# A change to a kernel

A Trainium2 kernel in raw Bass. Each change is traced through the code before it is run; then its result is given, and at the end why.

## The inputs

From the reference program:

~~~python
kernel_name = 'mk_flamingo_gated_d1_seqx_r8_33a254'
~~~

The reference program's inputs, by name, type and shape:

~~~text
x: float32 [16, 128, 256]
ctx_2048: float32 [16, 128, 256]
g_xattn: float32 [1]
g_ffn: float32 [1]
L0_xattn_ssm_kernel: float32 [16, 256]
L0_xattn_D: float32 [16]
L0_ffn_Wg: float32 [256, 8]
L0_ffn_W1: float32 [8, 256, 352]
L0_ffn_W3: float32 [8, 256, 352]
L0_ffn_W2: float32 [8, 352, 256]
L0_ffn_sw1: float32 [256, 352]
L0_ffn_sw3: float32 [256, 352]
L0_ffn_sw2: float32 [352, 256]
~~~

## The kernel

This version passes the check below. Parts that the changes do not touch are left out, as marked.

~~~python
from contextlib import ExitStack
import concourse.bass as bass
from concourse import mybir
F32 = mybir.dt.float32
F32R = mybir.dt.float32r
I32 = mybir.dt.int32
ALU = mybir.AluOpType
ACT = mybir.ActivationFunctionType
AX_X = mybir.AxisListType.X
P = 128
B, CH, L = 16, 128, 256
DH = 8
H = CH // DH
BLK = L // P
NG = 4
GB = B // NG
PL = BLK * GB
NPL = 36
KVH = NPL * PL
QPL = 12
CW = QPL * PL
E, HID, CAP = 8, 352, B * CH // 8
KPAD = L + P - 1
HC = (0, 128, HID - 128)
AGAIN = 2 * 128 - HC[2]
GUW, DW = 2 * 2 * HID, 3 * L
ROW = L + 2
EPS = 1e-5
UNITS = H // 2
CONV = NG * UNITS
XRING, BRING = 3, 3
F0_SLOT = 17
OUT_OF_RANGE = 4096.0
SHARED_USES = 31
SLOTS = F0_SLOT + SHARED_USES
SPLIT_SLOTS = {0: 12, 1: 18}
WIDE_USES = CONV + 2 - F0_SLOT
SGS = 3
LAG = 2
PRODS = 3
POOL_UNITS = (1, 3, 5)
def by_pool(s):
    return s % UNITS in POOL_UNITS
def pool_slots(s):
    return sum(by_pool(k) for k in range(s + 1))
def wait_products(eng, s, by_dve, by_gpsimd):
    if by_pool(s):
        eng.wait_ge(by_gpsimd, pool_slots(s))
    else:
        eng.wait_ge(by_dve, s + 1 - pool_slots(s))
STEPS = {
# ... lines 52 to 55 left out
PREPARING = ("ln1_stats", "ln1_scale", "ln1_apply", "turn_q")
def due(step, s):
    g, late = divmod(s - STEPS[step], UNITS)
    g += 1 if step in PREPARING else -1
    low = 1 if step in PREPARING else 0
    return g if late == 0 and low <= g < NG else -1
def kv_due(s):
    g, u = divmod(s, UNITS)
    return (g + 1, u // 2) if u % 2 == 0 and g + 1 < NG else (-1, 0)
def transposing_uses():
    uses = [("q", 0, 0), ("q", 0, 1)]
    for s in range(SLOTS):
        for what, step, parts in (("r", "residual", 2), ("q", "turn_q", 2), ("xT", "turn_xT", 2),
                                  ("logits", "logits", 1), ("pos", "places", 1)):
            if due(step, s) >= 0:
                uses += [(what, due(step, s), k) for k in range(parts)]
    uses += [("xe", e, 0) for e in range(E)]
    return uses
TP = transposing_uses()
TP_AT = {use: n for n, use in enumerate(TP)}
BY_ACT = {"q": True, "xT": False, "xe": False, "r": False, "logits": False, "pos": False}
def feed_forward_uses():
    uses = []
    for n in range(16):
        uses += [("gu", n, 0), ("gu", n, 1)]
        if n > 0:
            uses += [("y", n - 1, 0)]
        uses += [("gu", n, 2)]
    return uses + [("y", 15, 0)]
FU = feed_forward_uses()
FU_AT = {use: n for n, use in enumerate(FU)}
GU_SEQ = [use for use in FU if use[0] == "gu"]
GU_NUM = {use: n for n, use in enumerate(GU_SEQ)}
def rounding_due(n):
    if n == len(FU) - 1:
        return len(GU_SEQ) - 1
    return GU_NUM[FU[n]] - 1 if FU[n][0] == "gu" else -1
def weight_set(blk):
    return max(0, blk - 7)
def build(nc, x, ctxt, kpad, skip_d, g_x, g_f, wg, w1, w3, w2, sw1, sw3, sw2, out):
    xd = nc.dram_tensor("xd_scratch", (E * CAP, ROW), F32, kind="Internal").ap()
    base = nc.dram_tensor("base_scratch", (B * CH, L), F32, kind="Internal").ap()
    out_rows = out.rearrange("b c l -> (b c) l")
    with ExitStack() as ctx:
        def sb(name, shape, dt=F32):
            return ctx.enter_context(nc.sbuf_tensor(name, shape, dt))
        def sem(name):
            return ctx.enter_context(nc.semaphore(name))
# ... lines 104 to 106 left out
        kv = sb("kv", [P, 2, H * KVH])
# ... lines 108 to 116 left out
        wgh = sb("wgh", [P, 2, E], F32R)
        wgl = sb("wgl", [P, 2, E], F32R)
        w_gu = sb("w_gu", [P, GUW])
        w_d = sb("w_d", [P, DW])
        wh_gu = sb("wh_gu", [P, 2, GUW], F32R)
        wl_gu = sb("wl_gu", [P, 2, GUW], F32R)
        wh_d = sb("wh_d", [P, 2, DW], F32R)
        wl_d = sb("wl_d", [P, 2, DW], F32R)
        sg = sb("sg", [P, SGS, 256])
        hTh = sb("hTh", [P, 2, 3, 256], F32R)
        hTl = sb("hTl", [P, 2, 3, 256], F32R)
        stats = sb("stats", [P, GB, 6])
        mv = sb("mv", [P, GB, 2])
        veps = sb("veps", [P, GB])
# ... lines 131 to 158 left out
        after, o = kv[:, 0, :], 0
        xe = after[:, o:o + XRING * 2 * ROW].rearrange("p (i t n) -> p i t n", i=XRING, t=2)
        o += XRING * 2 * ROW
        bg = after[:, o:o + BRING * 2 * L].rearrange("p (i t n) -> p i t n", i=BRING, t=2)
        o += BRING * 2 * L
        fin = after[:, o:o + 4 * L].rearrange("p (i t n) -> p i t n", i=2, t=2)
        w_gu2, w_d2 = kv[:, 1, 0:GUW], kv[:, 1, GUW:GUW + DW]
        tok = sb("tok", [P, E, 2], I32)
        tv = sb("tv", [P, 2])
        z = [ctx.enter_context(nc.psum_tensor(f"z{i}", [P, 2, 512], F32)) for i in range(2)]
        fb = [ctx.enter_context(nc.psum_tensor(f"fb{i}", [P, 512], F32)) for i in range(2)]
        tp = [ctx.enter_context(nc.psum_tensor(f"tp{i}", [P, 512], F32)) for i in range(2)]
# ... lines 171 to 173 left out
        toep_in = [sem(f"toep_in{k}") for k in range(4)]
        small_in = sem("small_in")
        weights_in = [sem(f"weights_in{w}") for w in range(2)]
        wg_high = sem("wg_high")
        wg_low = sem("wg_low")
        w_high = sem("w_high")
        w_low_dve = sem("w_low_dve")
        w_low_pool = sem("w_low_pool")
        xd_zeroed = sem("xd_zeroed")
        pool_consts = sem("pool_consts")
        dve_consts = sem("dve_consts")
# ... lines 185 to 202 left out
        f_ready = sem("f_ready")
        silu_done = sem("silu_done")
        x_high = sem("x_high")
        h_high = sem("h_high")
        h_low = sem("h_low")
        f_free = sem("f_free")
        shifted = sem("shifted")
        exp_done = sem("exp_done")
# ... lines 211 to 222 left out
        def view(t, off, dims, parts=P):
            a = t[:]
            row = a.ap[0][0]
            return bass.AP(a.tensor, a.offset + off, [[row, parts], *dims])
        def tp_wait(eng, n):
            if n >= 2:
                by_act = BY_ACT[TP[n - 2][0]]
                count = sum(BY_ACT[TP[k][0]] == by_act for k in range(n - 1))
                eng.wait_ge(tp_free_act if by_act else tp_free_dve, count)
        def f_bank(n):
            if n < WIDE_USES:
                return fb[n % 2][:, :], n - 2
            m = n - WIDE_USES + WIDE_USES % 2
            k = m % 6
            bank = fb[k][:, :] if k < 2 else z[(k - 2) // 2][:, k % 2, :]
            if m < 2:
                return bank, n - 2
            return bank, (n - 6 if m >= 6 else None)
        def plain(ap):
            return ap.bitcast(F32)
        def as_loaded(w):
            if w >= 2 and w % 2 == 0:
                return w_gu2, w_d2, weights_in[1], 64 * (w // 2)
            return w_gu[:, :], w_d[:, :], weights_in[0], 64 * ((w + 1) // 2 + 1)
        def turned(n):
            return sum(use[0] in ("xT", "xe") for use in TP[:n + 1])
        def wait_high(eng, w, part):
            eng.wait_ge(w_high, 2 * w + part + 1)
        def weights_split(eng, w):
            eng.wait_ge(w_low_dve, 2 * w + 2)
            eng.wait_ge(w_low_pool, w + 1)
        norms = [("ln1", 0)]
        for s in range(SLOTS):
            norms += [(what, due(what + "_stats", s)) for what in ("ln1", "ln2") if due(what + "_stats", s) >= 0]
        NORM_AT = {what: n for n, what in enumerate(norms)}
        def norm_read(eng, n):
            what, g = norms[n]
            eng.wait_ge(xn_done if what == "ln1" else xrow_done, g + 1)
        def load_rows(sp, e):
            if e == 0:
                for i in range(2):
                    sp.wait_ge(scattered[i], 16 * B // 2)
            if e >= XRING:
                sp.wait_ge(tp_ready, TP_AT[("xe", e - XRING, 0)] + 1)
                sp.wait_ge(tok_done, e - XRING + 1)
                sp.wait_ge(f_free, FU_AT[("y", 8 + e - XRING, 0)] + 1)
            sp.dma_start(xe[:, e % XRING, :, :],
                         xd[e * CAP:(e + 1) * CAP, :].rearrange("(t p) n -> p t n", p=P)).then_inc(xe_in[e % XRING], 16)
        def kv_planes(g, c, o, a, dims_kv, dims_ct):
            return (view(kv, (g % 2) * H * KVH + 4 * c * KVH + o, [[KVH, 4], *dims_kv]),
                    view(ct, (g % 2) * H * CW + 4 * c * CW + a, [[CW, 4], *dims_ct]))
        def kv_products(eng, g, c, first, done):
            n = 4 - first
            dst, left = kv_planes(g, c, 64 * first, 0, [[64, n], [1, 64]], [[0, n], [1, 64]])
            _, right = kv_planes(g, c, 0, PL * first, [], [[PL, n], [1, 64]])
            eng.tensor_tensor(dst, left, right, ALU.mult)
            dst, left = kv_planes(g, c, 256, 0, [[1, 32]], [[1, 32]])
            _, right = kv_planes(g, c, 0, 32, [], [[1, 32]])
            eng.tensor_tensor(dst, left, right, ALU.mult).then_inc(done, 1)
        def kv_place_free(eng, g):
            eng.wait_ge(ctx_in[g], 16)
            if g >= 2:
                eng.wait_ge(z_ready, UNITS * (g - 1))
# ... lines 286 to 289 left out
            def mul(o, zo, qo, od, zd, qd):
                return eng.tensor_tensor(view(prod, p0 + o, [[512, 2], *od]), view(src, zc + zo, [[stride, 2], *zd]),
                                         view(qr, q0 + qo, [[CW, 2], *qd]), ALU.mult)
# ... lines 293 to 299 left out
        def _(sp):
            def load_ctx(g):
                if g >= 2:
                    sp.wait_ge(kv_pool, 4 * (g - 2) + 3)
                    sp.wait_ge(kv_square, 4 * (g - 2) + 3)
                    if g == 2:
                        sp.wait_ge(kv_dve, 1)
                sp.dma_start(ct[:, g % 2, :], ctxt[g]).then_inc(ctx_in[g], 16)
            def load_x(g):
                sp.dma_start(x_sb[:, GB * g:GB * (g + 1), :],
                             x[GB * g:GB * (g + 1)].rearrange("b c l -> c b l")).then_inc(x_in[g], 16)
            def load_toeplitz(k):
                src = bass.AP(kpad.tensor, kpad.offset + 4 * k * KPAD, [[1, P], [KPAD, 4], [1, L]])
                sp.dma_start(toep[:, 4 * k:4 * k + 4, :], src).then_inc(toep_in[k], 16)
            def load_weights(w):
                if w == 2:
                    sp.wait_ge(z_ready, CONV)
                elif w >= 1:
                    weights_split(sp, max(0, w - 2))
                a1, a3, a2 = (sw1, sw3, sw2) if w == 0 else (w1[w - 1], w3[w - 1], w2[w - 1])
                gu, down, done, _ = as_loaded(w)
                for m, a in ((0, a1), (1, a3)):
                    sp.dma_start(gu[:, m * 2 * HID:(m + 1) * 2 * HID].rearrange("p (k n) -> p k n", k=2),
                                 a.rearrange("(k p) n -> p k n", p=P)).then_inc(done, 16)
                sp.dma_start(down[:, 0:2 * L].rearrange("p (k n) -> p k n", k=2),
                             a2[0:256, :].rearrange("(k p) n -> p k n", p=P)).then_inc(done, 16)
                sp.dma_start(down[AGAIN:P, 2 * L:3 * L], a2[256:HID, :]).then_inc(done, 16)
            sp.dma_start(ct[:, 0, 0:4 * CW], ctxt[0, :, 0:4 * CW]).then_inc(ctx_first, 16)
            load_toeplitz(0)
            load_x(0)
# ... lines 330 to 336 left out
            load_ctx(1)
            load_x(1)
            load_weights(0)
            load_x(2)
            load_x(3)
            load_ctx(2)
            sp.wait_ge(dve_consts, 5)
            xd_flat = xd.rearrange("(p q r) n -> q p (r n)", p=P, q=4)
            for k in range(4):
                sp.dma_start(xd_flat[k], zeros).then_inc(xd_zeroed, 16)
            load_ctx(3)
            load_weights(1)
            load_weights(3)
            for n in range(8):
                sp.wait_ge(f_free, FU_AT[("y", n, 0)] + 1)
                for dst in (out, base.rearrange("(b c) l -> b c l", c=CH)):
                    sp.dma_start(dst[2 * n:2 * n + 2].rearrange("b c l -> c b l"),
# ... lines 354 to 356 left out
                if n == 6:
                    for e in range(2):
                        load_rows(sp, e)
            for e in range(2, E):
                load_rows(sp, e)
                if e + 2 <= E:
                    load_weights(e + 2)
            for i in range(2):
                sp.wait_ge(stored[i], 16 * 2 * (E // 2))
        @block.gpsimd
        def _(pool):
            linked = [0]
            def chain(ins):
                linked[0] += 1
                ins.then_inc(plink, 1)
                pool.wait_ge(plink, linked[0])
            def scale_and_bias(n):
                pool.wait_ge(stats_done, n + 1)
                if n >= 1:
                    norm_read(pool, n - 1)
                chain(pool.tensor_tensor(rstd[:, :], veps[:, :], mhalf[:, :], ALU.pow))
                pool.tensor_tensor(nbias[:, :], mneg[:, :], rstd[:, :], ALU.mult).then_inc(rstd_done, 1)
# ... lines 379 to 382 left out
            pool.affine_select(out=anti[:, :], in_=anti[:, :], compare_op=ALU.not_equal, fill=1.0, base=1 - P,
                               pattern=[[1, P]], channel_multiplier=1).then_inc(pool_consts, 1)
            pool.wait_ge(dve_consts, 5)
            kv_place_free(pool, 0)
            kv_products(pool, 0, 1, 1, kv_pool)
# ... lines 388 to 390 left out
            pool.affine_select(out=tri[:, :], in_=ones[:, :], compare_op=ALU.is_ge, fill=0.0, base=-1,
                               pattern=[[1, P]], channel_multiplier=-1).then_inc(pool_consts, 1)
            pool.iota(ebase[:, :, :], pattern=[[0, GB], [CAP, E]], base=0, channel_multiplier=0,
                      allow_small_or_imprecise_dtypes=True).then_inc(pool_consts, 1)
            pool.iota(prio[:, :, :], pattern=[[0, GB], [-1, E]], base=E, channel_multiplier=0,
                      allow_small_or_imprecise_dtypes=True).then_inc(pool_consts, 1)
            def split_up(w):
                wait_high(pool, w, 0)
                up = slice(2 * HID, 4 * HID)
                pool.tensor_tensor(wl_gu[:, w % 2, up], as_loaded(w)[0][:, up], plain(wh_gu[:, w % 2, up]),
                                   ALU.subtract).then_inc(w_low_pool, 1)
            for s in range(SLOTS):
                for what in ("ln1", "ln2"):
# ... lines 404 to 416 left out
                if s == CONV:
                    pool.wait_ge(z_ready, CONV)
                    pool.memset(bg[:, :, :, :], 0.0).then_inc(pool_consts, 1)
                    pool.memset(w_d2[0:AGAIN, 2 * L:3 * L], 0.0).then_inc(pool_consts, 1)
                g = due("scatter", s)
                if g >= 0:
                    if g == 0:
# ... lines 424 to 439 left out
            def gather(e):
                pool.wait_ge(tok_done, e + 1)
                if e == 0:
                    pool.wait_ge(base_stored, 16 * 16)
                    pool.wait_ge(pool_consts, 7)
                if e >= BRING:
                    pool.wait_ge(f_free, FU_AT[("y", 8 + e - BRING, 0)] + 1)
                for t in range(2):
                    pool.indirect_dma_start(
                        out=bg[:, e % BRING, t, :], out_offset=None, in_=base,
                        in_offset=bass.IndirectOffsetOnAxis(ap=tok[:, e, t:t + 1], axis=0),
                        bounds_check=B * CH - 1, oob_is_err=False).then_inc(gathered[e % BRING], 16)
# ... lines 452 to 465 left out
        def _(act):
            def normalise(n, dst, free):
                what, g = norms[n]
                act.wait_ge(rstd_done, n + 1)
                free()
                for b in range(GB):
                    last = act.activation(dst(b), x_sb[:, GB * g + b, :], ACT.Identity,
                                          bias=nbias[:, b:b + 1], scale=rstd[:, b:b + 1])
                last.then_inc(xn_done if what == "ln1" else xrow_done, 1)
            def norm1(g):
                def free():
                    if g >= 1:
                        act.wait_ge(tp_ready, TP_AT[("q", g - 1, 1)] + 1)
                normalise(NORM_AT[("ln1", g)], lambda b: xn[:, b, :], free)
            def norm2(g):
                def free():
                    if g == 1:
                        act.wait_ge(xd_zeroed, 16 * 4)
                    if g >= 2:
                        act.wait_ge(scattered[g % 2], 16 * GB)
                normalise(NORM_AT[("ln2", g)], lambda b: xrow[:, g % 2, b, 0:L], free)
            def squares(g, c):
                kv_place_free(act, g)
                dst, src = kv_planes(g, c, 0, 0, [[1, 64]], [[1, 64]])
                act.activation(dst, src, ACT.Square).then_inc(kv_square, 1)
            def z_copy(s):
                k = pool_slots(s)
                act.wait_ge(z_ready, s + 1)
                if k > 2:
                    act.wait_ge(prods_pool, k - 2)
                act.activation(view(zs, ((k - 1) % 2) * 2 * KVH, [[KVH, 2], [1, KVH]]),
                               z[s % 2][:, :, 0:KVH], ACT.Copy).then_inc(zs_done, 1)
# ... lines 498 to 511 left out
            def xT_high(g):
                if g >= 2:
                    act.wait_ge(f_ready, FU_AT[("gu", 2 * (g - 2) + 1, 2)] + 1)
                for k in range(2):
                    n = TP_AT[("xT", g, k)]
                    act.wait_ge(tp_ready, n + 1)
                    act.activation(xTh[:, g % 2, k, :], tp[n % 2][:, :], ACT.Copy).then_inc(x_high, 1)
            def exponentials(g):
                act.wait_ge(shifted, g + 1)
                if g >= 1:
                    act.wait_ge(gate_done, g)
                act.activation(ex[:, :, :], sh[:, :, :], ACT.Exp).then_inc(exp_done, 1)
            def silu(n):
                kind, blk, c = FU[n]
                if kind != "gu":
                    return
                k = GU_NUM[FU[n]]
                act.wait_ge(f_ready, n + 1)
                if k >= SGS:
                    act.wait_ge(h_low, k - SGS + 1)
                bank, _ = f_bank(n)
                act.activation(sg[:, k % SGS, :], bank[:, 0:256], ACT.Silu).then_inc(silu_done, 1)
            def hidden_high(n):
                k = rounding_due(n)
                if k < 0:
                    return
                _, blk, c = GU_SEQ[k]
                act.wait_ge(f_free, FU_AT[GU_SEQ[k]] + 1)
                if blk >= 2:
                    act.wait_ge(f_ready, FU_AT[("y", blk - 2, 0)] + 1)
                act.activation(hTh[:, blk % 2, c, :], sg[:, k % SGS, :], ACT.Copy).then_inc(h_high, 1)
            def xe_high(e):
                n = TP_AT[("xe", e, 0)]
                act.wait_ge(tp_ready, n + 1)
                act.wait_ge(f_ready, FU_AT[("gu", (5, 7)[e] if e < 2 else 8 + e - 2, 2)] + 1)
                act.activation(xTh[:, e % 2, :, 0:CAP], tp[n % 2][:, :].rearrange("p (k n) -> p k n", k=2),
                               ACT.Copy).then_inc(x_high, 1)
            def weights_high(w, part):
                i = w % 2
                gu, down, done, count = as_loaded(w)
                if part == 0:
                    act.wait_ge(done, count)
                elif w == 2:
                    act.wait_ge(pool_consts, 7)
                if w >= 2:
                    before = w + 7 - 2
                    act.wait_ge(f_ready, FU_AT[("gu", before, 2) if part == 0 else ("y", before, 0)] + 1)
                src, dst = ((gu, wh_gu), (down, wh_d))[part]
                act.activation(dst[:, i, :], src, ACT.Copy).then_inc(w_high, 1)
            act.wait_ge(small_in, 16 * 4)
            act.activation(tg[:, :], gates[:, :], ACT.Tanh).then_inc(tanh_done, 1)
            act.activation(wgh[:, :, :], wg_sb[:, :, :], ACT.Copy).then_inc(wg_high, 1)
            norm1(0)
            for c in range(1, 4):
                squares(0, c)
            q_copy(0)
            for s in range(SLOTS):
                if s < CONV and by_pool(s):
                    z_copy(s)
                if s >= F0_SLOT:
                    silu(s - F0_SLOT)
                    hidden_high(s - F0_SLOT)
                if kv_due(s)[0] >= 0:
                    squares(*kv_due(s))
                if due("ln1_apply", s) >= 0:
# ... lines 577 to 584 left out
                    exponentials(due("exp", s))
                for w in SPLIT_SLOTS:
                    if s == SPLIT_SLOTS[w]:
                        weights_high(w, 0)
                        weights_high(w, 1)
            xe_high(0)
            for n in range(SHARED_USES, len(FU)):
                kind, blk, c = FU[n]
                silu(n)
                hidden_high(n)
                if kind == "gu" and blk + 1 < 16:
                    if c == 0:
                        weights_high(weight_set(blk) + 1, 0)
                    elif c == 1:
                        xe_high(blk + 1 - 8)
                    else:
                        weights_high(weight_set(blk) + 1, 1)
        @block.vector
        def _(dve):
            linked = [0]
            def chain(ins):
                linked[0] += 1
                ins.then_inc(link, 1)
                dve.wait_ge(link, linked[0])
# ... lines 609 to 620 left out
            def products(s):
                dve.wait_ge(z_ready, s + 1)
                dve.wait_ge(q_done, s // UNITS + 1)
                if s >= PRODS:
                    dve.wait_ge(reduced, s - PRODS + 1)
                multiply(dve, s, z[s % 2], 0, 512).then_inc(prods, 1)
            def add_terms(s):
                g, u = divmod(s, UNITS)
                wait_products(dve, s, prods, prods_pool)
                if g >= 2 and u == 0:
                    dve.wait_ge(tp_ready, TP_AT[("r", g - 2, 1)] + 1)
                o = (g % 2) * H * 64 + 2 * u * 64
                dve.tensor_reduce(view(r_sb, o, [[64, 2], [1, 64]]),
                                  view(prod, (s % PRODS) * 1024, [[512, 2], [1, 64], [64, 8]]),
                                  AX_X, ALU.add).then_inc(reduced, 1)
            def first_residual(g):
                for k in range(2):
                    n = TP_AT[("r", g, k)]
                    dve.wait_ge(tp_ready, n + 1)
                    if g == 0 and k == 0:
                        dve.wait_ge(tanh_done, 1)
                    xb = x_sb[:, GB * g + 2 * k:GB * g + 2 * k + 2, :].rearrange("p b l -> p (b l)")
                    ins = dve.scalar_tensor_tensor(out=xb, in0=tp[n % 2][:, :], scalar=tg[:, 0:1], in1=xb,
                                                   op0=ALU.mult, op1=ALU.add)
                    ins.then_inc(tp_free_dve, 1)
                dve.wait_ge(tp_free_dve, sum(not BY_ACT[k[0]] for k in TP[:n + 1]))
            def bcast(t):
                return view(t, 0, [[1, GB], [0, E]])
# ... lines 649 to 671 left out
            def gate(g):
                dve.wait_ge(exp_done, g + 1)
                chain(dve.tensor_reduce(se[:, :], ex[:, :, :], AX_X, ALU.add))
                chain(dve.reciprocal(gp[:, :], se[:, :]))
                if g == 1:
                    dve.wait_ge(xd_zeroed, 16 * 4)
                if g >= 2:
                    dve.wait_ge(scattered[g % 2], 16 * GB)
                dve.tensor_scalar(xrow[:, g % 2, :, L], gp[:, :], tg[:, 1:2], None,
                                  ALU.mult).then_inc(gate_done, 1)
# ... lines 682 to 693 left out
            def feed_forward(n):
                kind, blk, c = FU[n]
                bank, _ = f_bank(n)
                if kind == "gu":
                    k = GU_NUM[FU[n]]
                    dve.wait_ge(silu_done, k + 1)
                    dve.tensor_tensor(sg[:, k % SGS, :], bank[:, 256:512], sg[:, k % SGS, :],
                                      ALU.mult).then_inc(f_free, 1)
                elif blk < 8:
                    dve.wait_ge(f_ready, n + 1)
                    xb = x_sb[:, 2 * blk:2 * blk + 2, :].rearrange("p b l -> p (b l)")
                    dve.scalar_tensor_tensor(out=xb, in0=bank, scalar=tg[:, 1:2], in1=xb,
                                             op0=ALU.mult, op1=ALU.add).then_inc(f_free, 1)
                else:
                    e = blk - 8
                    dve.wait_ge(f_ready, n + 1)
                    dve.wait_ge(gathered[e % BRING], 32 * (e // BRING + 1))
                    if e >= 2:
                        dve.wait_ge(stored[e % 2], 32 * (e // 2))
                    for t in range(2):
                        ins = dve.scalar_tensor_tensor(
                            out=fin[:, e % 2, t, :], in0=bank[:, t * L:(t + 1) * L],
                            scalar=xe[:, e % XRING, t, L:L + 1], in1=bg[:, e % BRING, t, :],
                            op0=ALU.mult, op1=ALU.add)
                    ins.then_inc(f_free, 1)
            def turned_low(what, g, k, place):
                n = TP_AT[(what, g, k)]
                dve.wait_ge(x_high, turned(n))
                if what == "xT":
                    src, high, low = tp[n % 2][:, :], xTh[:, place, k, :], xTl[:, place, k, :]
                else:
                    src = tp[n % 2][:, :].rearrange("p (k n) -> p k n", k=2)
                    high, low = xTh[:, place, :, 0:CAP], xTl[:, place, :, 0:CAP]
                dve.tensor_tensor(low, src, plain(high), ALU.subtract).then_inc(tp_free_dve, 1)
            def hidden_low(n):
                k = rounding_due(n)
                if k < 0:
                    return
                _, blk, c = GU_SEQ[k]
                dve.wait_ge(h_high, k + 1)
                if blk >= 2:
                    dve.wait_ge(f_ready, FU_AT[("y", blk - 2, 0)] + 1)
                dve.tensor_tensor(hTl[:, blk % 2, c, :], sg[:, k % SGS, :], plain(hTh[:, blk % 2, c, :]),
                                  ALU.subtract).then_inc(h_low, 1)
            def weights_low(w, part):
                wait_high(dve, w, part)
                i = w % 2
                gu, down, _, _ = as_loaded(w)
                raw, high, low, cols = ((gu, wh_gu, wl_gu, slice(0, 2 * HID)), (down, wh_d, wl_d, slice(0, DW)))[part]
                dve.tensor_tensor(low[:, i, cols], raw[:, cols], plain(high[:, i, cols]),
                                  ALU.subtract).then_inc(w_low_dve, 1)
            def tokens_of_slots(e):
                dve.wait_ge(xe_in[e % XRING], 16 * (e // XRING + 1))
                v = xe[:, e % XRING, :, L + 1]
                chain(dve.tensor_scalar(tv[:, :], v, 0.0, OUT_OF_RANGE, ALU.is_equal, ALU.mult))
                ins = dve.scalar_tensor_tensor(out=tok[:, e, :], in0=tv[:, :], scalar=-1.0, in1=v,
                                               op0=ALU.add, op1=ALU.add)
                ins.then_inc(tok_done, 1)
                dve.wait_ge(tok_done, e + 1)
            dve.memset(mhalf[:, :], -0.5).then_inc(dve_consts, 1)
            dve.memset(ones[:, :], 1.0).then_inc(dve_consts, 1)
            dve.memset(zeros, 0.0).then_inc(dve_consts, 1)
            dve.memset(acc[:, 0, :], 0.0).then_inc(dve_consts, 1)
            dve.memset(w_d[0:AGAIN, 2 * L:3 * L], 0.0).then_inc(dve_consts, 1)
            dve.wait_ge(dve_consts, 5)
            def add_skip(k):
                dve.wait_ge(toep_in[k], 16)
                for h in range(4 * k, 4 * k + 4):
                    dve.scalar_tensor_tensor(out=toep[:, h, 0:P], in0=anti[:, :], scalar=d_bc[:, h:h + 1],
                                             in1=toep[:, h, 0:P], op0=ALU.mult, op1=ALU.add).then_inc(diag_added, 1)
# ... lines 764 to 767 left out
            dve.wait_ge(small_in, 16 * 4)
            dve.wait_ge(pool_consts, 2)
            for k in range(4):
                add_skip(k)
            dve.wait_ge(wg_high, 1)
            dve.tensor_tensor(wgl[:, :, :], wg_sb[:, :, :], plain(wgh[:, :, :]), ALU.subtract).then_inc(wg_low, 1)
            for s in range(SLOTS):
                if s < CONV and not by_pool(s):
                    products(s)
                if LAG <= s < CONV + LAG:
                    add_terms(s - LAG)
                if s >= F0_SLOT:
                    feed_forward(s - F0_SLOT)
                    hidden_low(s - F0_SLOT)
                if due("residual", s) >= 0:
                    first_residual(due("residual", s))
                if due("ln1_stats", s) >= 0:
# ... lines 785 to 796 left out
                        turned_low("xT", due("turn_xT", s), k, due("turn_xT", s) % 2)
                for w in SPLIT_SLOTS:
                    if s == SPLIT_SLOTS[w]:
                        weights_low(w, 0)
                        weights_low(w, 1)
            turned_low("xe", 0, 0, 0)
            tokens_of_slots(0)
            for n in range(SHARED_USES, len(FU)):
                kind, blk, c = FU[n]
                if n == len(FU) - 1:
                    hidden_low(n)
                feed_forward(n)
                if n < len(FU) - 1:
                    hidden_low(n)
                if kind == "gu" and blk + 1 < 16:
                    if c == 0:
                        weights_low(weight_set(blk) + 1, 0)
                    elif c == 1:
                        turned_low("xe", blk + 1 - 8, 0, (blk + 1) % 2)
                        tokens_of_slots(blk + 1 - 8)
                    else:
                        weights_low(weight_set(blk) + 1, 1)
        @block.tensor
        def _(pe):
            def convolve(s):
                g, u = divmod(s, UNITS)
                c = u // 2
                if g == 0 and c == 0:
                    pe.wait_ge(kv_dve, 1)
                else:
                    pe.wait_ge(kv_pool, 4 * g + c)
                    pe.wait_ge(kv_square, 4 * g + c)
                if g == 0:
                    pe.wait_ge(diag_added, 2 * u + 2)
                if s >= 2:
                    wait_products(pe, s - 2, prods, zs_done)
                for k in range(2):
                    h = 2 * u + k
                    o = (g % 2) * H * KVH + h * KVH
                    pe.matmul(view(z[s % 2], k * 512 + GB, [[PL, NPL], [1, GB]]), toep[:, h, P:2 * P],
                              view(kv, o, [[PL, NPL], [1, GB]]), start=True, stop=False,
                              skip_group_check=True)
                    mm = pe.matmul(z[s % 2][:, k, 0:KVH], toep[:, h, 0:P], view(kv, o, [[1, KVH]]),
                                   start=False, stop=True, skip_group_check=True)
                mm.then_inc(z_ready, 1)
            def turn_q(g):
                pe.wait_ge(xn_done, g + 1)
                for k in range(BLK):
                    n = TP_AT[("q", g, k)]
                    tp_wait(pe, n)
                    for b in range(GB):
                        mm = pe.transpose(tp[n % 2][:, b * P:(b + 1) * P], xn[:, b, k * P:(k + 1) * P], ident[:, :])
                    mm.then_inc(tp_ready, 1)
            def turn_r(g):
                pe.wait_ge(reduced, UNITS * (g + 1))
                for k in range(2):
                    n = TP_AT[("r", g, k)]
                    tp_wait(pe, n)
                    for j in range(2 * BLK):
                        b, blk = 2 * k + j // BLK, j % BLK
                        src = view(r_sb, (g % 2) * H * 64 + blk * GB + b, [[PL, CH]])
                        mm = pe.transpose(tp[n % 2][:, j * P:(j + 1) * P], src, ident[:, :])
                    mm.then_inc(tp_ready, 1)
            def turn_xT(g):
                pe.wait_ge(xrow_done, g + 1)
                for k in range(2):
                    n = TP_AT[("xT", g, k)]
                    tp_wait(pe, n)
                    for b in range(GB):
                        mm = pe.transpose(tp[n % 2][:, b * P:(b + 1) * P],
                                          xrow[:, g % 2, b, k * P:(k + 1) * P], ident[:, :])
                    mm.then_inc(tp_ready, 1)
            def wait_xT(g):
                pe.wait_ge(tp_free_dve, sum(not BY_ACT[k[0]] for k in TP[:TP_AT[("xT", g, 1)] + 1]))
# ... lines 871 to 893 left out
            def feed_forward(n):
                kind, blk, c = FU[n]
                bank, before = f_bank(n)
                if before is None:
                    for s in (CONV - 2, CONV - 1):
                        wait_products(pe, s, prods, zs_done)
                elif before >= 0:
                    pe.wait_ge(f_free, before + 1)
                w = weight_set(blk)
                i = w % 2
                if kind == "gu":
                    if c == 0:
                        if blk < 8:
                            wait_xT(blk // 2)
                        else:
                            pe.wait_ge(tp_free_dve, sum(not BY_ACT[k[0]] for k in TP[:TP_AT[("xe", blk - 8, 0)] + 1]))
                        pe.wait_ge(w_low_dve, 2 * w + 1)
                        pe.wait_ge(w_low_pool, w + 1)
                    place = (blk // 2) % 2 if blk < 8 else blk % 2
                    first = (blk % 2) * 256 if blk < 8 else 0
                    for m in range(2):
                        for k in range(2):
                            col = (m * 2 + k) * HID + HC[c]
                            for j, (wt, xt) in enumerate(((wh_gu, xTh), (wl_gu, xTh), (wh_gu, xTl))):
                                mm = pe.matmul(bank[:, m * 256:(m + 1) * 256], wt[:, i, col:col + P],
                                               xt[:, place, k, first:first + 256],
                                               start=(k == 0 and j == 0), stop=(k == 1 and j == 2))
                    mm.then_inc(f_ready, 1)
                else:
                    pe.wait_ge(h_high, GU_NUM[("gu", blk, 2)] + 1)
                    pe.wait_ge(h_low, GU_NUM[("gu", blk, 2)] + 1)
                    pe.wait_ge(w_low_dve, 2 * w + 2)
                    for t in range(2):
                        for c in range(3):
                            for j, (ht, wt) in enumerate(((hTh, wh_d), (hTl, wh_d), (hTh, wl_d))):
                                mm = pe.matmul(bank[:, t * L:(t + 1) * L], ht[:, blk % 2, c, t * P:(t + 1) * P],
                                               wt[:, i, c * L:(c + 1) * L],
                                               start=(c == 0 and j == 0), stop=(c == 2 and j == 2))
                    mm.then_inc(f_ready, 1)
            def turn_xe(e):
                n = TP_AT[("xe", e, 0)]
                tp_wait(pe, n)
                pe.wait_ge(xe_in[e % XRING], 16 * (e // XRING + 1))
                for k in range(2):
                    for t in range(2):
                        mm = pe.transpose(tp[n % 2][:, k * CAP + t * P:k * CAP + (t + 1) * P],
                                          xe[:, e % XRING, t, k * P:(k + 1) * P], ident[:, :])
                mm.then_inc(tp_ready, 1)
            pe.wait_ge(pool_consts, 1)
            convolve(0)
            turn_q(0)
# ... lines 945 to 973 left out
def kernel(**inputs):
    import concourse.bacc as bacc
    from concourse.bass_utils import run_bass_kernel_spmd
    nc = bacc.Bacc("TRN2", target_bir_lowering=False, num_devices=1)
    arrays = lay_out(inputs)
    args = [nc.dram_tensor(name, v.shape, F32, kind="ExternalInput").ap() for name, v in arrays.items()]
    out = nc.dram_tensor("out", (B, CH, L), F32, kind="ExternalOutput").ap()
    build(nc, *args, out)
    r = run_bass_kernel_spmd(nc, [arrays], core_ids=[0])
    return r.results[0]["out"]
~~~

## The check

Each version is built for the chip and then run in the instruction-level simulator with its race detector on. The run must end, and the outputs must be finite and agree with the reference within bounds. A version can fail by a data race, a semaphore race, a deadlock, NaN or inf, wrong values, a read of memory that it has not written, or a refusal by the build. The simulator fills memory that was never written with NaN and refuses most reads of bytes that still belong to an earlier tile. The race detector takes semaphore waits and drains, with what follows from them, as order. Queue order serves between TensorE's matmuls and transposes, except in the row-tile case below; on another engine it does not order a compute instruction's write after an earlier compute instruction's read, whatever the distance. It also counts as data races, when nothing orders them, two engines on one PSUM bank and 32-partition quadrant, reads included; two matmuls from different row tiles of one tiling mode into one bank and quadrant; and two Pool instructions in which different Q7 cores both read or both write the same 16 partitions, the cores being counted from each operand's start partition. A wait on an engine's compute instruction covers its earlier compute instructions. Most reads of SBUF or PSUM bytes last written under another tensor's name are refused, padding included.

## Change 1, to the kernel above

~~~diff
--- before.py
+++ after.py
@@ -86,10 +86,6 @@
 FU_AT = {use: n for n, use in enumerate(FU)}
 GU_SEQ = [use for use in FU if use[0] == "gu"]
 GU_NUM = {use: n for n, use in enumerate(GU_SEQ)}
-def rounding_due(n):
-    if n == len(FU) - 1:
-        return len(GU_SEQ) - 1
-    return GU_NUM[FU[n]] - 1 if FU[n][0] == "gu" else -1
 def weight_set(blk):
     return max(0, blk - 7)
 def build(nc, x, ctxt, kpad, skip_d, g_x, g_f, wg, w1, w3, w2, sw1, sw3, sw2, out):
@@ -117,14 +113,11 @@
         wgh = sb("wgh", [P, 2, E], F32R)
         wgl = sb("wgl", [P, 2, E], F32R)
         w_gu = sb("w_gu", [P, GUW])
-        w_d = sb("w_d", [P, DW])
+        w_d = sb("w_d", [P, 2, DW])
         wh_gu = sb("wh_gu", [P, 2, GUW], F32R)
         wl_gu = sb("wl_gu", [P, 2, GUW], F32R)
-        wh_d = sb("wh_d", [P, 2, DW], F32R)
-        wl_d = sb("wl_d", [P, 2, DW], F32R)
         sg = sb("sg", [P, SGS, 256])
-        hTh = sb("hTh", [P, 2, 3, 256], F32R)
-        hTl = sb("hTl", [P, 2, 3, 256], F32R)
+        hT = sb("hT", [P, 2, 3, 256])
         stats = sb("stats", [P, GB, 6])
         mv = sb("mv", [P, GB, 2])
         veps = sb("veps", [P, GB])
@@ -162,7 +155,7 @@
         bg = after[:, o:o + BRING * 2 * L].rearrange("p (i t n) -> p i t n", i=BRING, t=2)
         o += BRING * 2 * L
         fin = after[:, o:o + 4 * L].rearrange("p (i t n) -> p i t n", i=2, t=2)
-        w_gu2, w_d2 = kv[:, 1, 0:GUW], kv[:, 1, GUW:GUW + DW]
+        w_gu2 = kv[:, 1, 0:GUW]
         tok = sb("tok", [P, E, 2], I32)
         tv = sb("tv", [P, 2])
         z = [ctx.enter_context(nc.psum_tensor(f"z{i}", [P, 2, 512], F32)) for i in range(2)]
@@ -174,6 +167,7 @@
         toep_in = [sem(f"toep_in{k}") for k in range(4)]
         small_in = sem("small_in")
         weights_in = [sem(f"weights_in{w}") for w in range(2)]
+        down_in = [sem(f"down_in{i}") for i in range(2)]
         wg_high = sem("wg_high")
         wg_low = sem("wg_low")
         w_high = sem("w_high")
@@ -203,8 +197,6 @@
         f_ready = sem("f_ready")
         silu_done = sem("silu_done")
         x_high = sem("x_high")
-        h_high = sem("h_high")
-        h_low = sem("h_low")
         f_free = sem("f_free")
         shifted = sem("shifted")
         exp_done = sem("exp_done")
@@ -242,15 +234,16 @@
             return ap.bitcast(F32)
         def as_loaded(w):
             if w >= 2 and w % 2 == 0:
-                return w_gu2, w_d2, weights_in[1], 64 * (w // 2)
-            return w_gu[:, :], w_d[:, :], weights_in[0], 64 * ((w + 1) // 2 + 1)
+                return w_gu2, weights_in[1], 32 * (w // 2)
+            return w_gu[:, :], weights_in[0], 32 * ((w + 1) // 2 + 1)
         def turned(n):
             return sum(use[0] in ("xT", "xe") for use in TP[:n + 1])
-        def wait_high(eng, w, part):
-            eng.wait_ge(w_high, 2 * w + part + 1)
         def weights_split(eng, w):
-            eng.wait_ge(w_low_dve, 2 * w + 2)
+            eng.wait_ge(w_low_dve, w + 1)
             eng.wait_ge(w_low_pool, w + 1)
+        def hidden_free(eng, blk):
+            if blk >= 2:
+                eng.wait_ge(f_ready, FU_AT[("y", blk - 2, 0)] + 1)
         norms = [("ln1", 0)]
         for s in range(SLOTS):
             norms += [(what, due(what + "_stats", s)) for what in ("ln1", "ln2") if due(what + "_stats", s) >= 0]
@@ -316,14 +309,18 @@
                     sp.wait_ge(z_ready, CONV)
                 elif w >= 1:
                     weights_split(sp, max(0, w - 2))
-                a1, a3, a2 = (sw1, sw3, sw2) if w == 0 else (w1[w - 1], w3[w - 1], w2[w - 1])
-                gu, down, done, _ = as_loaded(w)
+                a1, a3 = (sw1, sw3) if w == 0 else (w1[w - 1], w3[w - 1])
+                gu, done, _ = as_loaded(w)
                 for m, a in ((0, a1), (1, a3)):
                     sp.dma_start(gu[:, m * 2 * HID:(m + 1) * 2 * HID].rearrange("p (k n) -> p k n", k=2),
                                  a.rearrange("(k p) n -> p k n", p=P)).then_inc(done, 16)
-                sp.dma_start(down[:, 0:2 * L].rearrange("p (k n) -> p k n", k=2),
-                             a2[0:256, :].rearrange("(k p) n -> p k n", p=P)).then_inc(done, 16)
-                sp.dma_start(down[AGAIN:P, 2 * L:3 * L], a2[256:HID, :]).then_inc(done, 16)
+            def load_down(w):
+                a2 = sw2 if w == 0 else w2[w - 1]
+                if w >= 2:
+                    sp.wait_ge(f_ready, FU_AT[("y", w + 7 - 2, 0)] + 1)
+                sp.dma_start(w_d[:, w % 2, 0:2 * L].rearrange("p (k n) -> p k n", k=2),
+                             a2[0:256, :].rearrange("(k p) n -> p k n", p=P)).then_inc(down_in[w % 2], 16)
+                sp.dma_start(w_d[AGAIN:P, w % 2, 2 * L:3 * L], a2[256:HID, :]).then_inc(down_in[w % 2], 16)
             sp.dma_start(ct[:, 0, 0:4 * CW], ctxt[0, :, 0:4 * CW]).then_inc(ctx_first, 16)
             load_toeplitz(0)
             load_x(0)
@@ -337,6 +334,7 @@
             load_ctx(1)
             load_x(1)
             load_weights(0)
+            load_down(0)
             load_x(2)
             load_x(3)
             load_ctx(2)
@@ -346,6 +344,7 @@
                 sp.dma_start(xd_flat[k], zeros).then_inc(xd_zeroed, 16)
             load_ctx(3)
             load_weights(1)
+            load_down(1)
             load_weights(3)
             for n in range(8):
                 sp.wait_ge(f_free, FU_AT[("y", n, 0)] + 1)
@@ -357,10 +356,12 @@
                 if n == 6:
                     for e in range(2):
                         load_rows(sp, e)
+            load_down(2)
             for e in range(2, E):
                 load_rows(sp, e)
                 if e + 2 <= E:
                     load_weights(e + 2)
+                load_down(e + 1)
             for i in range(2):
                 sp.wait_ge(stored[i], 16 * 2 * (E // 2))
         @block.gpsimd
@@ -395,7 +396,7 @@
             pool.iota(prio[:, :, :], pattern=[[0, GB], [-1, E]], base=E, channel_multiplier=0,
                       allow_small_or_imprecise_dtypes=True).then_inc(pool_consts, 1)
             def split_up(w):
-                wait_high(pool, w, 0)
+                pool.wait_ge(w_high, w + 1)
                 up = slice(2 * HID, 4 * HID)
                 pool.tensor_tensor(wl_gu[:, w % 2, up], as_loaded(w)[0][:, up], plain(wh_gu[:, w % 2, up]),
                                    ALU.subtract).then_inc(w_low_pool, 1)
@@ -417,7 +418,6 @@
                 if s == CONV:
                     pool.wait_ge(z_ready, CONV)
                     pool.memset(bg[:, :, :, :], 0.0).then_inc(pool_consts, 1)
-                    pool.memset(w_d2[0:AGAIN, 2 * L:3 * L], 0.0).then_inc(pool_consts, 1)
                 g = due("scatter", s)
                 if g >= 0:
                     if g == 0:
@@ -441,7 +441,7 @@
                 pool.wait_ge(tok_done, e + 1)
                 if e == 0:
                     pool.wait_ge(base_stored, 16 * 16)
-                    pool.wait_ge(pool_consts, 7)
+                    pool.wait_ge(pool_consts, 6)
                 if e >= BRING:
                     pool.wait_ge(f_free, FU_AT[("y", 8 + e - BRING, 0)] + 1)
                 for t in range(2):
@@ -528,36 +528,21 @@
                 k = GU_NUM[FU[n]]
                 act.wait_ge(f_ready, n + 1)
                 if k >= SGS:
-                    act.wait_ge(h_low, k - SGS + 1)
+                    act.wait_ge(f_free, FU_AT[GU_SEQ[k - SGS]] + 1)
                 bank, _ = f_bank(n)
                 act.activation(sg[:, k % SGS, :], bank[:, 0:256], ACT.Silu).then_inc(silu_done, 1)
-            def hidden_high(n):
-                k = rounding_due(n)
-                if k < 0:
-                    return
-                _, blk, c = GU_SEQ[k]
-                act.wait_ge(f_free, FU_AT[GU_SEQ[k]] + 1)
-                if blk >= 2:
-                    act.wait_ge(f_ready, FU_AT[("y", blk - 2, 0)] + 1)
-                act.activation(hTh[:, blk % 2, c, :], sg[:, k % SGS, :], ACT.Copy).then_inc(h_high, 1)
             def xe_high(e):
                 n = TP_AT[("xe", e, 0)]
                 act.wait_ge(tp_ready, n + 1)
                 act.wait_ge(f_ready, FU_AT[("gu", (5, 7)[e] if e < 2 else 8 + e - 2, 2)] + 1)
                 act.activation(xTh[:, e % 2, :, 0:CAP], tp[n % 2][:, :].rearrange("p (k n) -> p k n", k=2),
                                ACT.Copy).then_inc(x_high, 1)
-            def weights_high(w, part):
-                i = w % 2
-                gu, down, done, count = as_loaded(w)
-                if part == 0:
-                    act.wait_ge(done, count)
-                elif w == 2:
-                    act.wait_ge(pool_consts, 7)
+            def weights_high(w):
+                gu, done, count = as_loaded(w)
+                act.wait_ge(done, count)
                 if w >= 2:
-                    before = w + 7 - 2
-                    act.wait_ge(f_ready, FU_AT[("gu", before, 2) if part == 0 else ("y", before, 0)] + 1)
-                src, dst = ((gu, wh_gu), (down, wh_d))[part]
-                act.activation(dst[:, i, :], src, ACT.Copy).then_inc(w_high, 1)
+                    act.wait_ge(f_ready, FU_AT[("gu", w + 7 - 2, 2)] + 1)
+                act.activation(wh_gu[:, w % 2, :], gu, ACT.Copy).then_inc(w_high, 1)
             act.wait_ge(small_in, 16 * 4)
             act.activation(tg[:, :], gates[:, :], ACT.Tanh).then_inc(tanh_done, 1)
             act.activation(wgh[:, :, :], wg_sb[:, :, :], ACT.Copy).then_inc(wg_high, 1)
@@ -570,7 +555,6 @@
                     z_copy(s)
                 if s >= F0_SLOT:
                     silu(s - F0_SLOT)
-                    hidden_high(s - F0_SLOT)
                 if kv_due(s)[0] >= 0:
                     squares(*kv_due(s))
                 if due("ln1_apply", s) >= 0:
@@ -585,20 +569,16 @@
                     exponentials(due("exp", s))
                 for w in SPLIT_SLOTS:
                     if s == SPLIT_SLOTS[w]:
-                        weights_high(w, 0)
-                        weights_high(w, 1)
+                        weights_high(w)
             xe_high(0)
             for n in range(SHARED_USES, len(FU)):
                 kind, blk, c = FU[n]
                 silu(n)
-                hidden_high(n)
                 if kind == "gu" and blk + 1 < 16:
                     if c == 0:
-                        weights_high(weight_set(blk) + 1, 0)
+                        weights_high(weight_set(blk) + 1)
                     elif c == 1:
                         xe_high(blk + 1 - 8)
-                    else:
-                        weights_high(weight_set(blk) + 1, 1)
         @block.vector
         def _(dve):
             linked = [0]
@@ -697,7 +677,8 @@
                 if kind == "gu":
                     k = GU_NUM[FU[n]]
                     dve.wait_ge(silu_done, k + 1)
-                    dve.tensor_tensor(sg[:, k % SGS, :], bank[:, 256:512], sg[:, k % SGS, :],
+                    hidden_free(dve, blk)
+                    dve.tensor_tensor(hT[:, blk % 2, c, :], bank[:, 256:512], sg[:, k % SGS, :],
                                       ALU.mult).then_inc(f_free, 1)
                 elif blk < 8:
                     dve.wait_ge(f_ready, n + 1)
@@ -725,23 +706,11 @@
                     src = tp[n % 2][:, :].rearrange("p (k n) -> p k n", k=2)
                     high, low = xTh[:, place, :, 0:CAP], xTl[:, place, :, 0:CAP]
                 dve.tensor_tensor(low, src, plain(high), ALU.subtract).then_inc(tp_free_dve, 1)
-            def hidden_low(n):
-                k = rounding_due(n)
-                if k < 0:
-                    return
-                _, blk, c = GU_SEQ[k]
-                dve.wait_ge(h_high, k + 1)
-                if blk >= 2:
-                    dve.wait_ge(f_ready, FU_AT[("y", blk - 2, 0)] + 1)
-                dve.tensor_tensor(hTl[:, blk % 2, c, :], sg[:, k % SGS, :], plain(hTh[:, blk % 2, c, :]),
-                                  ALU.subtract).then_inc(h_low, 1)
-            def weights_low(w, part):
-                wait_high(dve, w, part)
-                i = w % 2
-                gu, down, _, _ = as_loaded(w)
-                raw, high, low, cols = ((gu, wh_gu, wl_gu, slice(0, 2 * HID)), (down, wh_d, wl_d, slice(0, DW)))[part]
-                dve.tensor_tensor(low[:, i, cols], raw[:, cols], plain(high[:, i, cols]),
-                                  ALU.subtract).then_inc(w_low_dve, 1)
+            def weights_low(w):
+                dve.wait_ge(w_high, w + 1)
+                gate_cols = slice(0, 2 * HID)
+                dve.tensor_tensor(wl_gu[:, w % 2, gate_cols], as_loaded(w)[0][:, gate_cols],
+                                  plain(wh_gu[:, w % 2, gate_cols]), ALU.subtract).then_inc(w_low_dve, 1)
             def tokens_of_slots(e):
                 dve.wait_ge(xe_in[e % XRING], 16 * (e // XRING + 1))
                 v = xe[:, e % XRING, :, L + 1]
@@ -754,7 +723,7 @@
             dve.memset(ones[:, :], 1.0).then_inc(dve_consts, 1)
             dve.memset(zeros, 0.0).then_inc(dve_consts, 1)
             dve.memset(acc[:, 0, :], 0.0).then_inc(dve_consts, 1)
-            dve.memset(w_d[0:AGAIN, 2 * L:3 * L], 0.0).then_inc(dve_consts, 1)
+            dve.memset(w_d[0:AGAIN, :, 2 * L:3 * L], 0.0).then_inc(dve_consts, 1)
             dve.wait_ge(dve_consts, 5)
             def add_skip(k):
                 dve.wait_ge(toep_in[k], 16)
@@ -778,7 +747,6 @@
                     add_terms(s - LAG)
                 if s >= F0_SLOT:
                     feed_forward(s - F0_SLOT)
-                    hidden_low(s - F0_SLOT)
                 if due("residual", s) >= 0:
                     first_residual(due("residual", s))
                 if due("ln1_stats", s) >= 0:
@@ -797,25 +765,18 @@
                         turned_low("xT", due("turn_xT", s), k, due("turn_xT", s) % 2)
                 for w in SPLIT_SLOTS:
                     if s == SPLIT_SLOTS[w]:
-                        weights_low(w, 0)
-                        weights_low(w, 1)
+                        weights_low(w)
             turned_low("xe", 0, 0, 0)
             tokens_of_slots(0)
             for n in range(SHARED_USES, len(FU)):
                 kind, blk, c = FU[n]
-                if n == len(FU) - 1:
-                    hidden_low(n)
                 feed_forward(n)
-                if n < len(FU) - 1:
-                    hidden_low(n)
                 if kind == "gu" and blk + 1 < 16:
                     if c == 0:
-                        weights_low(weight_set(blk) + 1, 0)
+                        weights_low(weight_set(blk) + 1)
                     elif c == 1:
                         turned_low("xe", blk + 1 - 8, 0, (blk + 1) % 2)
                         tokens_of_slots(blk + 1 - 8)
-                    else:
-                        weights_low(weight_set(blk) + 1, 1)
         @block.tensor
         def _(pe):
             def convolve(s):
@@ -907,7 +868,7 @@
                             wait_xT(blk // 2)
                         else:
                             pe.wait_ge(tp_free_dve, sum(not BY_ACT[k[0]] for k in TP[:TP_AT[("xe", blk - 8, 0)] + 1]))
-                        pe.wait_ge(w_low_dve, 2 * w + 1)
+                        pe.wait_ge(w_low_dve, w + 1)
                         pe.wait_ge(w_low_pool, w + 1)
                     place = (blk // 2) % 2 if blk < 8 else blk % 2
                     first = (blk % 2) * 256 if blk < 8 else 0
@@ -920,15 +881,12 @@
                                                start=(k == 0 and j == 0), stop=(k == 1 and j == 2))
                     mm.then_inc(f_ready, 1)
                 else:
-                    pe.wait_ge(h_high, GU_NUM[("gu", blk, 2)] + 1)
-                    pe.wait_ge(h_low, GU_NUM[("gu", blk, 2)] + 1)
-                    pe.wait_ge(w_low_dve, 2 * w + 2)
+                    pe.wait_ge(f_free, FU_AT[("gu", blk, 2)] + 1)
+                    pe.wait_ge(down_in[i], 32 * (w // 2 + 1))
                     for t in range(2):
                         for c in range(3):
-                            for j, (ht, wt) in enumerate(((hTh, wh_d), (hTl, wh_d), (hTh, wl_d))):
-                                mm = pe.matmul(bank[:, t * L:(t + 1) * L], ht[:, blk % 2, c, t * P:(t + 1) * P],
-                                               wt[:, i, c * L:(c + 1) * L],
-                                               start=(c == 0 and j == 0), stop=(c == 2 and j == 2))
+                            mm = pe.matmul(bank[:, t * L:(t + 1) * L], hT[:, blk % 2, c, t * P:(t + 1) * P],
+                                           w_d[:, i, c * L:(c + 1) * L], start=(c == 0), stop=(c == 2))
                     mm.then_inc(f_ready, 1)
             def turn_xe(e):
                 n = TP_AT[("xe", e, 0)]
~~~

### Trace

**Step 1. Hunks in order.**
- `rounding_due` is removed.
- `w_d` grows to `[P, 2, DW]`. `wh_d`, `wl_d`, `hTh` and `hTl` go, and `hT [P, 2, 3, 256]` F32 comes.
- `w_d2` (a view of `kv[:, 1]`) goes.
- `down_in[0..1]` come; `h_high` and `h_low` go.
- `as_loaded` returns three values with counts in units of 32. `wait_high` goes, `weights_split` uses `w + 1`, and `hidden_free` is new.
- `load_weights` loses the down DMAs; `load_down(w)` is new, called for 0, 1, 2 and `e + 1`.
- Pool: `split_up` waits `w_high` `w + 1`, the memset of `w_d2` goes, and the gather waits `pool_consts` 6.
- ACT: `silu` waits `f_free`; `hidden_high` and weight part 1 go.
- DVE: the gu product is written to `hT`; `hidden_low` and weight part 1 go; the memset covers both places of `w_d`.
- PE: the `y` use does plain F32 matmuls on `hT` and `w_d`.

**Step 2. Dangling names and space.** `as_loaded` is used in `load_weights`, `split_up`, `weights_high` and `weights_low`, each taking three values or `[0]`. No printed line still names `h_low`, `w_d2` or `wait_high`. Bytes per partition: `w_d` adds 3072 and `hT` adds 6144, while the four dropped tensors free 4 × 6144. Space shrinks. Semaphores go up by two and down by two.

**Step 3. Are all of `w_d`'s bytes written before the read?** `AGAIN` = 256 - 224 = 32. `load_down` writes columns 0:512 on all partitions and columns 512:768 on partitions 32 to 127 from 96 rows of `a2[256:352]`. `dve.memset(w_d[0:AGAIN, :, 2 * L:3 * L], 0.0)` writes partitions 0 to 31 of both places. The two never overlap, so `load_down(0)`, issued before `sp.wait_ge(dve_consts, 5)`, does not race with the memset. PE sees the memset because `y` waits `f_free`, a later DVE increment. Later loads leave the zero rows alone. Every byte has a writer under the name `w_d`.

**Step 4. Down loads against reads.** `weight_set`: blocks 0 to 7 give 0, block 8 gives 1, block 15 gives 8. `load_down(2)` waits `FU_AT[("y", 7, 0)] + 1`, the last reader of set 0. `load_down(3)` waits y 8, the reader of set 1. `load_down(8)` waits y 13, the reader of set 6. Each overwrite therefore follows the completed matmuls of its place.
The reverse direction is `pe.wait_ge(down_in[i], 32 * (w // 2 + 1))`: w=0 gives 32, w=1 gives 32, w=2 gives 64, w=7 gives 128 and w=8 gives 160. Place 0 receives sets 0, 2, 4, 6, 8 (160 in all) and place 1 receives 1, 3, 5, 7 (128). All agree.

**Step 5. Can different increments meet a `down_in` wait?** The Trainium skill's DMA page warns that two DMAs in flight sharing a semaphore can fill each other's count. Here the two DMAs of one set share it, but the wait asks for the full 32 of both. The next set on that semaphore is issued only after a `y` whose matmuls ran after PE's wait for the previous set. Blocks 0 to 7 all wait 32 before y 7 completes. No ambiguity.

**Step 6. `weights_in` counts.** Sets 0, 1 and 3 give 32, 64 and 96 on `weights_in[0]`; set 2 gives 32 and set 4 gives 64 on `weights_in[1]`. Two DMAs of 16 per set match. `load_weights(1)` waits `weights_split(0)`: `w_low_dve` 1 and `w_low_pool` 1, both after ACT's wait. `load_weights(3)` waits split 1 and `load_weights(4)` waits split 2. The call of `load_weights(2)` is not printed; no hunk touches it.

**Step 7. Does the new wait on SP make a cycle?** In iteration e, SP does `load_rows(e)`, `load_weights(e + 2)`, then `load_down(e + 1)`, waiting y(e+6) on PE. For e=2 that is y 8, needing set 1 (down loaded early) and rows 0. PE reaches y 8 after gu(9,0) and gu(9,1), which need weight set 2 and rows 1, both issued before. ACT and DVE at block 9 want set 3 (issued before the loop) and rows 2 (this iteration).
For e=5: y 11 needs down set 4, issued at e=3; gu(12,·) needs weight set 5, issued at e=3, and rows 4. For e=7: y 13 needs down set 6 (e=5), weights 7 (e=5) and rows 6.
Could an unseen `turn_xe` placement hurt? The next `load_rows(e + 1)` already waited `f_free` of y(8 + e + 1 - 3) = y(e+6), which follows that `f_ready`. So the new wait delays nothing that was not already held. `load_down(2)` waits y 7, whose `f_free` the n=7 trip already took. No cycle.

**Step 8. `hT` and `sg`.** DVE writes `hT[:, blk % 2, c, :]` after `hidden_free`, i.e. y(blk-2). gu(blk,0) is use 4·blk-1 and y(blk-2) is use 4·blk-3, earlier on PE, so the write is ordered and the wait cannot stick. PE reads after `pe.wait_ge(f_free, FU_AT[("gu", blk, 2)] + 1)`; `f_free` gains one per use in FU order on DVE, so this covers chunks 0 to 2. For the last block, gu(15,2) is use 61 and y(15) is use 62, so the count is 62, reached by DVE before its own `y` wait.
ACT overwrites `sg` slot k % 3 after `f_free` of gu k-3, the only reader of that slot. For k=3 that is gu(1,0) waiting for gu(0,0): count 1. Closed at the start and in the steady state.

**Step 9. Weight splitting.** ACT increments `w_high` once per set, in order 0 (slot 12), 1 (slot 18), 2 (use 31, gu(8,0)) and so on. DVE and Pool wait `w + 1`. `wh_gu` place w % 2 is overwritten after gu(w+5,2); for w=2 this is gu(7,2), the last reader. DVE and Pool writes to `wl_gu` follow through `w_high`. PE waits `w + 1` on both low counts. Consistent.

**Step 10. `pool_consts`.** Printed increments are anti, tri, ebase, prio, bg and the dropped `w_d2`: six against a count of 7, so one lies in left-out lines. One removed gives 6, and bg's memset stays last. The gather's 6 therefore still covers bg. ACT's old wait guarded only the dropped memset.

**Step 11. Operands.** `hT` and `w_d` slices are both F32, the stationary 128 × 128 and the moving 128 × 256, into half a PSUM bank. `convolve` already has printed plain F32 matmuls on `toep` and `kv`, and the PSUM page caps an output at 512 fp32. Group t=1's `start` clears bits of a finished group, which only matters to later accumulation. DVE's gu product has one PSUM input and one SBUF input, all starting at partition 0. Bank reuse still goes through `f_free` or `wait_products`. Chunk 2's duplicated hidden rows 224 to 255 meet the zero rows of `w_d`. Unsplit F32 replaces three rounded terms, so the sum stays comparable or finer.

**Step 12. Weighing.** Nothing found fails. The riskiest new access is the DMA rewriting `w_d` under PE's reads, closed by `sp.wait_ge(f_ready, FU_AT[("y", w + 7 - 2, 0)] + 1)` and the matching `down_in` wait. Left-out lines remain a small doubt. The forecast is that the version passes.

Verdict before the run: it passes the check (chance of passing: 92 in 100).

### Result

The version passed the check. It also gave the right result on a Trainium2 chip.

## Why change 1 passed

A near version deadlocked:

~~~text
DeadlockException: Deadlock detected!
simulate(): machine quiescent with 17 timeline(s) still parked — deadlock:
  Core 0: SP waits for PE, PE waits for SP.
  Core 0: SP is stuck at I-94 (DMACopy, kernel.py:319): f_ready (Sem144) is 31 and must be >= 38. PE I-2702 (Matmult, kernel.py:873) would add 1, but comes 17 instructions after I-2683, where PE is stuck; 32 more instructions would add to it.
  Core 0: PE is stuck at I-2683 (Matmult, kernel.py:891): xe_in0 (Sem159) is 0 and must be >= 16. SP I-125 (DMACopy, kernel.py:262) would add 16, but comes 21 instructions after I-94, where SP is st
~~~

From that version to this one:

~~~diff
--- before.py
+++ after.py
@@ -310,9 +310,11 @@
                 elif w >= 1:
                     weights_split(sp, max(0, w - 2))
-                a1, a3, a2 = (sw1, sw3, sw2) if w == 0 else (w1[w - 1], w3[w - 1], w2[w - 1])
+                a1, a3 = (sw1, sw3) if w == 0 else (w1[w - 1], w3[w - 1])
                 gu, done, _ = as_loaded(w)
                 for m, a in ((0, a1), (1, a3)):
                     sp.dma_start(gu[:, m * 2 * HID:(m + 1) * 2 * HID].rearrange("p (k n) -> p k n", k=2),
                                  a.rearrange("(k p) n -> p k n", p=P)).then_inc(done, 16)
+            def load_down(w):
+                a2 = sw2 if w == 0 else w2[w - 1]
                 if w >= 2:
                     sp.wait_ge(f_ready, FU_AT[("y", w + 7 - 2, 0)] + 1)
@@ -333,4 +335,5 @@
             load_x(1)
             load_weights(0)
+            load_down(0)
             load_x(2)
             load_x(3)
@@ -342,4 +345,5 @@
             load_ctx(3)
             load_weights(1)
+            load_down(1)
             load_weights(3)
             for n in range(8):
@@ -353,8 +357,10 @@
                     for e in range(2):
                         load_rows(sp, e)
+            load_down(2)
             for e in range(2, E):
                 load_rows(sp, e)
                 if e + 2 <= E:
                     load_weights(e + 2)
+                load_down(e + 1)
             for i in range(2):
                 sp.wait_ge(stored[i], 16 * 2 * (E // 2))
~~~

The easiest place to break was the new wait in `load_down`: `sp.wait_ge(f_ready, FU_AT[("y", w + 7 - 2, 0)] + 1)` makes the in-order SP stream wait for PE, so nothing PE needs before that `y` may be issued behind it.

The near version had this wait inside `load_weights`. The message's 38 fits only w = 3: y 8 is use 37, while w = 2 would give 34. So SP parked in `load_weights(3)`, which is called before the `for n in range(8)` loop. PE had finished 31 uses, all of SHARED_USES, and was parked on `xe_in0 ... must be >= 16`. That increment comes from `load_rows(sp, 0)`, reached only at n == 6, behind the parked SP. Rows 0 feed block 8, so y 8 could never run.

This version keeps `load_weights(3)` free of that wait. It issues `load_down(2)` after the loop, and `load_down(e + 1)` after `load_rows(sp, e)` and `load_weights(e + 2)`. `load_down(3)` still waits for 38, but rows 0 to 2 and weight sets 3 and 4 are then issued. Later trips wait for y(e+6), whose inputs were issued earlier. The rule, a cycle of waits between two in-order streams, comes from the code and the message.

The trace in hindsight. The forecast was right. Step 7 decided it: it walked e = 2, 5 and 7 and found rows and weights issued before each wait; the near run confirms that this order was the danger.

Step 8 is false in "gu(15,2) is use 61 and y(15) is use 62, so the count is 62": gu(15,2) is use 62, y(15) is use 63 and the count is 63. Its conclusion stands. Step 7's "The next `load_rows(e + 1)`" does not exist for e = 7; only the final waits on `stored` follow there, so its conclusion stands too.

Steps 6, 7 and 10 rested partly on left-out lines (the call of `load_weights(2)` for step 6 and for step 7's "weight set 2", one `pool_consts` increment for step 10); step 7's "down set" argument used printed calls. The pass settles those doubts for the checker, and settles step 11's numerical expectation as within bounds; the separate chip run gave the right result.

To carry over. When a change adds a wait on PE's progress to a DMA-issuing stream, compute which use the wait names and check that every load PE needs before that use is issued earlier on the same stream, especially for prefetches called ahead of the loop.
